# A change to a kernel

A Trainium2 kernel in Tile for eight cores. Each change is traced through the code before it is run; then its result is given, and at the end why.

## The inputs

From the reference program:

~~~python
kernel_name = 'mk_macaron_d1_jaxref_r4_5c4b86'
~~~

The reference program's inputs, by name, type and shape, before any split over the cores:

~~~text
L0_attn_x: bfloat16 [2, 2048, 256]
L0_attn_W_dq: bfloat16 [256, 64]
L0_attn_W_uq: bfloat16 [64, 256]
L0_attn_W_dkv: bfloat16 [256, 64]
L0_attn_W_uk: bfloat16 [64, 256]
L0_attn_W_uv: bfloat16 [64, 256]
L0_attn_W_o: bfloat16 [256, 256]
L0_ffn_wqkv: bfloat16 [2, 256, 1536]
L0_ffn_q_scale: bfloat16 [2, 64]
L0_ffn_k_scale: bfloat16 [2, 64]
L0_ffn_wo: bfloat16 [2, 512, 256]
L0_ffn_ln_g: bfloat16 [2, 256]
L0_ffn_ln_b: bfloat16 [2, 256]
L0_ffn_w1: bfloat16 [2, 256, 1364]
L0_ffn_b1: bfloat16 [2, 1364]
L0_ffn_w2: bfloat16 [2, 682, 256]
L0_ffn_b2: bfloat16 [2, 256]
~~~

## The kernel

This version passes the check below.

~~~python
import ml_dtypes
import numpy as np
import concourse.bass as bass
from concourse import mybir
A = mybir.ActivationFunctionType
O = mybir.AluOpType
X = mybir.AxisListType.X
F16 = mybir.dt.float16
F32 = mybir.dt.float32
BF = mybir.dt.bfloat16
GROUP = [list(range(8))]
T = 512
HALO = 128
NEG = -1.0e30
MSC = 64.0
def input_shard_spec():
    return {
        "L0_attn_x": ("core_a", ("core_b", "hbm"), None),
        "L0_attn_W_uq": (None, ("core_a", "core_b", "hbm")),
        "L0_attn_W_uk": (None, ("core_a", "core_b", "hbm")),
        "L0_attn_W_uv": (None, ("core_a", "core_b", "hbm")),
    }
def _tables():
    half = np.arange(32, dtype=np.float64) * 2
    inv = 1.0 / 10000.0 ** (half / 64)
    base = (half + 0.4 * 64) / (1.4 * 64)
    pos = np.arange(-HALO, T, dtype=np.float64)
    ang = pos[None] * inv[:, None]
    sc = base[:, None] ** ((pos[None] - 192) / 64)
    cq, sq = 8.0 * np.cos(ang) * sc, 8.0 * np.sin(ang) * sc
    ck, sk = np.cos(ang) / sc, np.sin(ang) / sc
    rep = lambda t: np.tile(t, (4, 1))
    rope = np.stack([rep(cq), rep(sq), rep(ck), rep(sk)], 1).astype(np.float32)
    eye = np.eye(128)
    kk, qq = np.arange(128)[:, None], np.arange(128)[None]
    tri = np.where(kk <= qq, 0.0, NEG)
    blk = np.kron(np.eye(4), np.ones((32, 32)))
    kbias = np.zeros((128, 1))
    kbias[16::32] = MSC
    mats = np.concatenate([m.astype(np.float64) for m in (eye, eye - 1 / 256, -np.ones((128, 128)) / 256, np.ones((128, 128)) / 256, blk, -eye / MSC, tri.T, tri, kbias)], 1)
    return rope.astype(np.float16), mats.astype(ml_dtypes.bfloat16)
class Net:
    def __init__(self, tc, ins, outs, P, PS):
        self.turns = {}
        self.pre = None
        self.tc, self.nc, self.ins, self.outs, self.P, self.PS = tc, tc.nc, ins, outs, P, PS
    def turn(self, key, n):
        c = self.turns.get(key, 0)
        self.turns[key] = c + 1
        return c % n
    def big(self, dt=F32, shape=None):
        t = f"big{self.turn('big', self.nbig)}"
        return self.PS.tile(shape or [128, 2, 512], dt, name=t, tag=t, bufs=1)
    def one(self, dt=F32, shape=None):
        t = f"one{self.turn('one', self.none)}"
        return self.PS.tile(shape or [128, 512], dt, name=t, tag=t, bufs=1)
    def tmp(self, shape, dt, tag, bufs=2):
        t = f"{tag}_{self.turn(tag, bufs)}"
        return self.P.tile(shape, dt, name=t, tag=t, bufs=1)
    def keep(self, shape, dt, name):
        return self.P.tile(shape, dt, name=name, tag=name, bufs=1)
    def after(self, inst, prev, why):
        self.tc.add_manual_dep(inst.ins, prev.ins.name, mybir.DependencyInfo(mybir.DependencyClass.NoSync, mybir.DependencyReason.DATA), reason=why)
    def setup(self):
        nc, ins, keep = self.nc, self.ins, self.keep
        rope, mats = _tables()
        nc.scalar.preload_act_table_set("natural_log_exp_and_others")
        xin = keep([128, 4, 256], BF, "xin")
        nc.sync.dma_start(out=xin[:], in_=ins["L0_attn_x"].rearrange("a (p t) d -> p (a t) d", p=128))
        self.xin = xin
        matb = keep([128, 1025], BF, "matb")
        mats_d = nc.inline_tensor(mats)
        nc.scalar.dma_start(out=matb[:], in_=mats_d[:, :])
        mat = lambda i: matb[:, 128 * i:128 * i + 128]
        self.eyeb, self.cen, self.mcen, self.var1, self.blk, self.meye = [mat(i) for i in range(6)]
        self.triq, self.trik = mat(6), mat(7)
        self.tri2 = matb[:, None, 768:1024].rearrange("p a (b c) -> p a b c", b=2).to_broadcast([128, 2, 2, 128])
        self.raw, self.wqkv, self.wqk = [], [], []
        wsrc = [ins["L0_ffn_wqkv"][l].rearrange("(k p) f -> p k f", p=128) for l in range(2)]
        self.raw = [self.tmp([128, 2, 1024], BF, "raw", 2) for l in range(2)]
        self.wqkv = [keep([128, 2, 512], BF, f"wv{l}") for l in range(2)]
        nc.sync.dma_start(out=self.raw[0][:], in_=wsrc[0][:, :, 0:1024])
        rows = keep([48, 128], BF, "rows")
        nc.gpsimd.memset(rows[:], 0.0)
        for n, r in (("L0_ffn_q_scale", 0), ("L0_ffn_k_scale", 4)):
            nc.gpsimd.dma_start(out=rows[r:r + 4, :].rearrange("r (j d) -> r j d", j=4), in_=ins[n].rearrange("l (h d) -> (l h) d", h=2)[:, None, :].to_broadcast([4, 4, 32]))
        for n, r in (("L0_ffn_ln_g", 8), ("L0_ffn_ln_b", 12), ("L0_ffn_b2", 16)):
            nc.gpsimd.dma_start(out=rows[r:r + 4, :], in_=ins[n].rearrange("l (k p) -> (l k) p", p=128))
        b1d = ins["L0_ffn_b1"]
        for l in range(2):
            for g in range(2):
                nc.gpsimd.dma_start(out=rows[20 + 11 * l + 5 * g:25 + 11 * l + 5 * g, :], in_=b1d[l, 682 * g:682 * g + 640].rearrange("(c p) -> c p", p=128))
            nc.gpsimd.dma_start(out=rows[30 + 11 * l:31 + 11 * l, :].rearrange("r (g f) -> r g f", g=2)[:, :, 0:42], in_=b1d[l:l + 1, :].rearrange("l (g f) -> l g f", g=2)[:, :, 640:682])
        ropef = keep([128, 4, HALO + T], F16, "ropef")
        rope_d = nc.inline_tensor(rope)
        nc.scalar.dma_start(out=ropef[:], in_=rope_d[:, :, :])
        self.ropef = ropef
        cst = keep([128, 4], F32, "cst")
        flag_d = nc.inline_tensor(np.tile(np.array([0, 1, 1, 1, 0, 1, 1, 1], np.float32)[:, None], (1, 128)))
        pid = nc.scalar.partition_id()
        nc.scalar.dma_start(out=cst[:, 3:4], in_=flag_d[bass.ds(pid, 1), :].rearrange("a p -> p a"))
        nc.vector.memset(cst[:, 1:2], 1e-5)
        nc.vector.memset(cst[:, 2:3], 1e-30)
        self.kbias, self.eps, self.tiny, self.flag = cst[:, 0:1], cst[:, 1:2], cst[:, 2:3], cst[:, 3:4]
        nc.scalar.dma_start(out=self.wqkv[0][:], in_=wsrc[0][:, :, 1024:1536])
        self.wo = [keep([128, 4, 256], BF, f"wo{l}") for l in range(2)]
        self.w2 = [keep([128, 6, 256], BF, f"w2{l}") for l in range(2)]
        self.w1, self.b1, self.w1b = [None, None], [None, None], [None, None]
        self.wqk, self.tab, self.tah = [None, None], [None, None], [None, None]
        self.load_ff(0, nc.sync)
        nc.sync.dma_start(out=self.raw[1][:], in_=wsrc[1][:, :, 0:1024])
        nc.scalar.dma_start(out=self.wqkv[1][:], in_=wsrc[1][:, :, 1024:1536])
        eye16 = keep([128, 128], F16, "eye16")
        nc.vector.tensor_copy(eye16[:], self.eyeb)
        self.eye16 = eye16[:]
        nc.vector.tensor_copy(cst[:, 0:1], matb[:, 1024:1025])
        self.x16 = keep([128, 2, 1 + HALO + T], F16, "x16")
        self.xm16 = keep([128, 2, 1 + T], F16, "xm16")
        self.r32 = keep([128, 2, T], F32, "r32")
        self.x32 = keep([128, 2, T], F32, "x32")
        self.QK = [keep([128, 2, 2, HALO + T], F16, f"QK{p}") for p in range(2)]
        self.vA = keep([128, 5, 8, 65], F16, "vA")
        nc.vector.memset(self.vA[:, 1:5, :, 64:65], 1.0)
        nc.vector.tensor_copy(self.vA[:, 0, :, 64:65], self.flag[:, None, :].to_broadcast([128, 8, 1]))
        self.hT = keep([128, 6, T], F16, "hT")
        nc.gpsimd.memset(self.hT[:, 5, :], 0.0)
        self.rls = keep([128, 16, 2, 4], F32, "rls")
        self.onesb = keep([128, 1], BF, "onesb")
        nc.vector.memset(self.onesb[:], 1.0)
        self.load_x()
        self.cols = keep([128, 48], F32, "cols")
        self.colb = keep([128, 48], BF, "colb")
        tp = self.one(BF, [128, 48])
        nc.tensor.transpose(tp[:], rows[:], self.eyeb[0:48, 0:48])
        nc.vector.tensor_copy(self.cols[:], tp[:])
        nc.vector.tensor_copy(self.colb[:], tp[:])
        self.b2 = lambda l, k: self.cols[:, 16 + 2 * l + k:17 + 2 * l + k]
        self.prep_qk(0)
    def prep_qk(self, l):
        nc, keep = self.nc, self.keep
        wp = keep([128, 2, 2, 2, 2, 128], BF, f"wqk{l}")
        for two in range(2):
            nc.vector.tensor_copy(wp[:].rearrange("p k w q t (h d) -> p (k w q) t h d", h=4)[:, :, two, :, :],
                                  self.raw[l][:].rearrange("p k (w h t d) -> p (k w) h t d", w=4, h=4, t=2)[:, :, :, two, :])
        eng = nc.vector if l == 0 else nc.gpsimd
        tab = keep([128, 2, 2, 2, T], F16, f"tab{l}")
        tah = keep([128, 2, 2, HALO], F16, f"tah{l}")
        for t in range(2):
            for h in range(2):
                cq, ck = self.cols[:, 2 * l + h:2 * l + h + 1], self.cols[:, 4 + 2 * l + h:5 + 2 * l + h]
                eng.tensor_scalar(tab[:, t, h, 0, :], self.ropef[:, t, HALO:], cq, None, op0=O.mult)
                eng.tensor_scalar(tab[:, t, h, 1, :], self.ropef[:, 2 + t, HALO:], ck, None, op0=O.mult)
                eng.tensor_scalar(tah[:, t, h, :], self.ropef[:, 2 + t, 0:HALO], ck, None, op0=O.mult)
        self.wqk[l], self.tab[l], self.tah[l] = wp, tab, tah
    def load_ff(self, l, eng):
        nc, ins = self.nc, self.ins
        self.w1b[l] = self.tmp([128, 2, 1364], BF, "w1b", 1)
        eng.dma_start(out=self.w1b[l][:], in_=ins["L0_ffn_w1"][l].rearrange("(k p) f -> p k f", p=128))
        eng.dma_start(out=self.wo[l][:], in_=ins["L0_ffn_wo"][l].rearrange("(k p) f -> p k f", p=128))
        nc.gpsimd.memset(self.w2[l][:, 5, :], 0.0)
        eng.dma_start(out=self.w2[l][:, 0:5, :], in_=ins["L0_ffn_w2"][l, 0:640].rearrange("(k p) f -> p k f", p=128))
        eng.dma_start(out=self.w2[l][0:42, 5, :], in_=ins["L0_ffn_w2"][l, 640:682])
    def prep_ff(self, l):
        nc, keep, w1b = self.nc, self.keep, self.w1b[l]
        w1 = keep([128, 2, 11, 128], F16, f"w1s{l}")
        w1p = keep([128, 2, 128], BF, f"w1p{l}")
        nc.gpsimd.memset(w1p[:], 0.0)
        for g in range(2):
            nc.gpsimd.tensor_copy(w1p[:, :, 64 * g:64 * g + 42], w1b[:, :, 682 * g + 640:682 * g + 682])
        for k in range(2):
            lg = self.cols[:, 8 + 2 * l + k:9 + 2 * l + k]
            nc.vector.tensor_scalar(w1[:, k, 0:10, :].rearrange("p (g c) f -> p g (c f)", g=2), w1b[:, k, :].rearrange("p (g f) -> p g f", g=2)[:, :, 0:640], lg, None, op0=O.mult)
            nc.vector.tensor_scalar(w1[:, k, 10, :], w1p[:, k, :], lg, None, op0=O.mult)
        pb = self.one()
        for c in range(11):
            for k in range(2):
                if c < 10:
                    o = 128 * c if c < 5 else 682 + 128 * (c - 5)
                    lh = w1b[:, k, o:o + 128]
                else:
                    lh = w1p[:, k, :]
                nc.tensor.matmul(pb[:, c:c + 1], lh, self.colb[:, 12 + 2 * l + k:13 + 2 * l + k], start=(k == 0), stop=(k == 1))
        b1 = keep([128, 11], F32, f"b1{l}")
        nc.vector.tensor_tensor(b1[:], pb[:, 0:11], self.cols[:, 20 + 11 * l:31 + 11 * l], op=O.add)
        self.w1[l], self.b1[l] = w1, b1
    def load_mla(self):
        nc, ins, keep = self.nc, self.ins, self.keep
        wd = keep([128, 2, 128], BF, "wd")
        nc.sync.dma_start(out=wd[:, :, 0:64], in_=ins["L0_attn_W_dq"].rearrange("(k p) f -> p k f", p=128))
        nc.sync.dma_start(out=wd[:, :, 64:128], in_=ins["L0_attn_W_dkv"].rearrange("(k p) f -> p k f", p=128))
        wu = keep([128, 2, 64], BF, "wu")
        wuv = keep([128, 2, 32], BF, "wuv")
        nc.gpsimd.memset(wu[:], 0.0)
        nc.gpsimd.memset(wuv[:], 0.0)
        for h in range(2):
            nc.sync.dma_start(out=wu[0:64, h, 32 * h:32 * h + 16], in_=ins["L0_attn_W_uq"][:, 16 * h:16 * h + 16])
        nc.sync.dma_start(out=wu[64:128, 0, :].rearrange("p (h d) -> p h d", h=2)[:, :, 0:16], in_=ins["L0_attn_W_uk"].rearrange("p (h d) -> p h d", h=2))
        nc.sync.dma_start(out=wuv[64:128, :, 0:16], in_=ins["L0_attn_W_uv"].rearrange("p (h d) -> p h d", h=2))
        nc.gpsimd.tensor_scalar(wu[0:64], wu[0:64], 0.25, None, op0=O.mult)
        woA = keep([128, 2, 256], BF, "woA")
        nc.sync.dma_start(out=woA[:], in_=ins["L0_attn_W_o"].rearrange("(k p) f -> p k f", p=128))
        eye32 = keep([128, 128], F32, "eye32")
        nc.gpsimd.tensor_copy(eye32[:], self.eyeb)
        self.wd, self.wu, self.wuv, self.woA, self.eye32 = wd, wu, wuv, woA, eye32[:]
    def norm(self, src, w):
        nc = self.nc
        xc = self.big()[:, :, 0:w]
        for k in range(2):
            nc.tensor.matmul(xc[:, k, :], self.cen, src(k), start=True, stop=False)
            nc.tensor.matmul(xc[:, k, :], self.mcen, src(1 - k), start=False, stop=True)
        sq = self.tmp([128, 2, w], BF, "sq")
        nc.scalar.activation(sq[:], xc, A.Square)
        va = self.one(shape=[128, w])
        for k in range(2):
            nc.tensor.matmul(va[:], self.var1, sq[:, k, :], start=(k == 0), stop=(k == 1))
        rs = self.tmp([128, w], F32, "rs")
        ln = nc.scalar.activation(rs[:], va[:], A.Ln, bias=self.eps)
        if self.pre is not None:
            self.after(ln, self.pre, "table set ahead of the norm")
        last = nc.scalar.activation(rs[:], rs[:], A.Exp, scale=-0.5)
        return xc, rs, last
    def normed(self, src, out, w):
        xc, rs, last = self.norm(src, w)
        self.nc.vector.tensor_tensor(out, xc, rs[:, None, :].to_broadcast([128, 2, w]), op=O.mult)
        return last
    def halo_exchange(self):
        nc, tc = self.nc, self.tc
        send = self.tmp([128, 2, 129], F16, "hsend")
        nc.gpsimd.tensor_copy(send[:], self.r32[:, :, T - 129:T])
        ev = self.tmp([128, 8, 2, 129], F16, "hev", 1)
        with tc.collective(replica_groups=GROUP, shared_outs=[ev[:]], sems=1) as cc:
            (recv,) = cc.sems
            cc.remote_dma_broadcast_einops(ev[:], send[:], remote_sem=recv, repeat="R p k f -> S p R k f")
            cc.wait_inc(recv, 16, acquire=[ev[:]])
        slot = (nc.gpsimd.partition_id() + 7) % 8
        nc.gpsimd.tensor_scalar(self.x16[:, :, 0:129], ev[:, bass.ds(slot, 1), :, :].rearrange("p a k f -> p (a k) f"), self.flag, None, op0=O.mult)
    def col_exchange(self):
        nc, tc = self.nc, self.tc
        send = self.tmp([128, 2], F16, "csend")
        nc.vector.tensor_copy(send[:], self.r32[:, 1, T - 1:T].to_broadcast([128, 2]))
        ev = self.tmp([128, 8, 2], F16, "cev")
        with tc.collective(replica_groups=GROUP, shared_outs=[ev[:]], sems=1) as cc:
            (recv,) = cc.sems
            cc.remote_dma_broadcast_einops(ev[:], send[:], remote_sem=recv, repeat="R p f -> S p R f")
            cc.wait_inc(recv, 16, acquire=[ev[:]])
        slot = (nc.gpsimd.partition_id() + 7) % 8
        nc.gpsimd.tensor_scalar(self.xm16[:, 1, 0:1], ev[:, bass.ds(slot, 1), 0:1].rearrange("p a f -> p (a f)"), self.flag, None, op0=O.mult)
    def rope(self, ps, w, cos, sin, dst, eng):
        nc = self.nc
        raw = self.tmp([128, 2, w], F16, "rawqk", 3)
        nc.scalar.activation(raw[:], ps, A.Copy)
        sq = self.tmp([128, 2, w], BF, "sq")
        nc.vector.tensor_tensor(sq[:], raw[:], raw[:], op=O.mult)
        ss = self.one(shape=[128, w])
        for h in range(2):
            nc.tensor.matmul(ss[:], self.blk, sq[:, h, :], start=(h == 0), stop=(h == 1))
        rn = self.tmp([128, w], F32, "rs")
        nc.scalar.activation(rn[:], ss[:], A.Ln, bias=self.tiny)
        nc.scalar.activation(rn[:], rn[:], A.Exp, scale=-0.5)
        qn = self.tmp([128, 2, w], F16, "qn")
        nc.vector.scalar_tensor_tensor(qn[:], rn[:, None, :].to_broadcast([128, 2, w]), 1e12, raw[:], op0=O.min, op1=O.mult)
        m1 = self.tmp([128, 2, w], F16, "m1")
        m2 = self.tmp([128, 2, w], F16, "m2")
        v = lambda t: t[:].rearrange("p h (g n) -> p h g n", g=2)
        nc.vector.tensor_tensor(v(m1), v(qn), cos, op=O.mult)
        eng.tensor_tensor(v(m2), v(qn), sin, op=O.mult)
        dst(0, v(m1)[:, 0], v(m2)[:, 1], O.subtract)
        dst(1, v(m1)[:, 1], v(m2)[:, 0], O.add)
    def qk_w(self, l, which, p, half, k):
        return self.wqk[l][:, k, which, p, half, :]
    def xcols(self, k, lo, n):
        c = 129 + lo - k
        return self.x16[:, k, c:c + n]
    def proj(self, l, p, hf):
        nc, o = self.nc, 256 * hf
        ps = self.big()
        for h in range(2):
            for qk in range(2):
                for k in range(2):
                    nc.tensor.matmul(ps[:, h, 256 * qk:256 * qk + 256], self.qk_w(l, qk, p, h, k), self.xcols(k, o, 256), start=(k == 0), stop=(k == 1))
        tab = self.tab[l]
        def dst(h, a, b, op):
            nc.vector.tensor_tensor(self.QK[p][:, h, :, HALO + o:HALO + o + 256], a, b, op=op)
        self.rope(ps[:], 512, tab[:, 0, :, :, o:o + 256], tab[:, 1, :, :, o:o + 256], dst, nc.vector)
    def proj_halo(self, l):
        nc = self.nc
        ps = self.one(shape=[128, 2, 256])
        for h in range(2):
            for p in range(2):
                for k in range(2):
                    nc.tensor.matmul(ps[:, h, 128 * p:128 * p + 128], self.qk_w(l, 1, p, h, k), self.xcols(k, -HALO, HALO), start=(k == 0), stop=(k == 1))
        tah = self.tah[l]
        def dst(h, a, b, op):
            for p in range(2):
                nc.vector.tensor_tensor(self.QK[p][:, h, 1, 0:HALO], a[:, p, :], b[:, p, :], op=op)
        bc = lambda t: tah[:, t, :, None, :].to_broadcast([128, 2, 2, HALO])
        self.rope(ps[:], 256, bc(0), bc(1), dst, nc.vector)
    def layer(self, l):
        nc = self.nc
        self.oT = self.tmp([128, 4, T], F16, "oT", 1)
        self.pr = {}
        self.vproj(l, 4)
        self.proj(l, 0, 1)
        self.proj(l, 0, 0)
        self.vproj(l, 3)
        self.proj(l, 1, 1)
        self.proj(l, 1, 0)
        self.scores(1, 0, 0)
        self.vproj(l, 2)
        self.scores(1, 0, 1)
        self.proj_halo(l)
        self.scores(1, 1, 0)
        self.vproj(l, 1)
        self.scores(1, 1, 1)
        self.vproj(l, 0)
        self.scores(0, 0, 0)
        self.mix(1, 0)
        self.scores(0, 0, 1)
        self.mix(1, 1)
        self.scores(0, 1, 0)
        self.wo_half(l, 1)
        self.scores(0, 1, 1)
        self.col_exchange()
        self.mix(0, 0)
        if self.w1[l] is None:
            self.prep_ff(l)
        self.mix(0, 1)
        h16 = [None, None]
        spans = ((0, 257), (257, T))
        a, b = spans[1]
        h16[1] = self.tmp([128, 2, b - a], F16, "h16")
        last = self.normed(lambda k: self.xm16[:, k, 1 - k + a:1 - k + b], h16[1][:], b - a)
        self.wo_half(l, 0)
        self.feed(l, *spans[1], h16[1], last)
        a, b = spans[0]
        h16[0] = self.tmp([128, 2, b - a], F16, "h16")
        last = self.normed(lambda k: self.xm16[:, k, 1 - k + a:1 - k + b], h16[0][:], b - a)
        self.feed_out(l, *spans[1])
        if l == 0:
            self.halo_exchange()
        self.feed(l, *spans[0], h16[0], last)
        self.feed_out(l, *spans[0])
        if l == 0 and self.wqk[1] is None:
            self.prep_qk(1)
            self.load_ff(1, nc.sync)
            self.load_mla()
    def wo_half(self, l, hf):
        nc, sl = self.nc, slice(256 * hf, 256 * hf + 256)
        wo = self.one(shape=[128, 2, 256])
        for m in (1, 0):
            for k in range(4):
                nc.tensor.matmul(wo[:, m, :], self.wo[l][:, k, 128 * m:128 * m + 128], self.oT[:, k, sl], start=(k == 0), stop=(k == 3))
        nc.vector.tensor_tensor(self.r32[:, :, sl], wo[:], self.r32[:, :, sl], op=O.add)
        nc.scalar.activation(self.xm16[:, :, 1 + 256 * hf:257 + 256 * hf], self.r32[:, :, sl], A.Copy)
    def feed(self, l, a, b, h16, prev):
        nc, sl, b1, n = self.nc, slice(a, b), self.b1[l], b - a
        mm = lambda c, out: [nc.tensor.matmul(out, self.w1[l][:, k, c, :], h16[:, k, :], start=(k == 0), stop=(k == 1)) for k in range(2)]
        gelus = []
        for c in (10, 0, 1, 2, 3, 4):
            gg = self.tmp([128, 257], F16, "gg", 3)[:, 0:n]
            if c == 10:
                pa = self.one()[:, 0:n]
                mm(10, pa)
                g = nc.scalar.activation(gg[0:42, :], pa[64:106, :], A.Gelu, bias=b1[64:106, 10:11])
                nc.vector.scalar_tensor_tensor(self.hT[0:42, 5, sl], pa[0:42, :], b1[0:42, 10:11], gg[0:42, :], op0=O.add, op1=O.mult)
            else:
                if c % 2:
                    pg, pa = self.one()[:, 0:n], self.one()[:, 0:n]
                else:
                    ps = self.big()[:, :, 0:n]
                    pg, pa = ps[:, 1, :], ps[:, 0, :]
                mm(5 + c, pg)
                mm(c, pa)
                g = nc.scalar.activation(gg, pg, A.Gelu, bias=b1[:, 5 + c:6 + c])
                nc.vector.scalar_tensor_tensor(self.hT[:, c, sl], pa, b1[:, c:c + 1], gg, op0=O.add, op1=O.mult)
            self.after(g, prev, "gelu after the other table set")
            gelus.append(g)
        pre = nc.scalar.preload_act_table_set("natural_log_exp_and_others")
        for g in gelus:
            self.after(pre, g, "table set after the last gelu")
        self.pre = pre
    def feed_out(self, l, a, b):
        nc, sl, n = self.nc, slice(a, b), b - a
        y = self.big()[:, :, 0:n]
        for m in range(2):
            for k in range(6):
                nc.tensor.matmul(y[:, m, :], self.w2[l][:, k, 128 * m:128 * m + 128], self.hT[:, k, sl], start=(k == 0), stop=(k == 5))
            nc.vector.scalar_tensor_tensor(self.r32[:, m, sl], y[:, m, :], self.b2(l, m), self.r32[:, m, sl], op0=O.add, op1=O.add)
        if l == 0:
            nc.scalar.activation(self.own16()[:, :, sl], self.r32[:, :, sl], A.Copy)
        else:
            nc.vector.scalar_tensor_tensor(self.x32[:, :, sl], self.r32[:, :, sl], 0.5, self.x32[:, :, sl], op0=O.mult, op1=O.add)
    def vproj(self, l, t):
        nc = self.nc
        ps = self.one()
        for k in range(2):
            nc.tensor.matmul(ps[:], self.xcols(k, 128 * (t - 1), 128), self.wqkv[l][:, k, :], start=(k == 0), stop=(k == 1))
        nc.scalar.activation(self.vA[:, t, :, 0:64], ps[:].rearrange("p (h d) -> p h d", h=8), A.Copy)
    def scores(self, hf, p, jj):
        nc, i0 = self.nc, 2 * hf
        s = self.big()
        for j in range(2):
            nc.tensor.matmul(s[:, j, :].rearrange("p (a b c) -> p a b c", a=2, b=2), self.eyeb, self.tri2, start=True, stop=True, skip_group_check=True)
        for kt, i, c, n in ((i0, i0, 0, 128), (i0 + 1, i0, 128, 256), (i0 + 2, i0 + 1, 384, 128)):
            for h in range(2):
                for j in range(2):
                    r = slice(64 * jj + 32 * j, 64 * jj + 32 * j + 32)
                    nc.tensor.matmul(s[:, j, c:c + n], self.QK[p][r, h, 1, 128 * kt:128 * kt + 128],
                                     self.QK[p][r, h, 0, HALO + 128 * i:HALO + 128 * i + n], start=False, stop=True, skip_group_check=True)
        if self.safe:
            for j in range(2):
                for qi in range(2):
                    self.subtract_max(s, j, qi, slice(64 * jj + 32 * j, 64 * jj + 32 * j + 32), i0 + qi, p)
        pr = self.tmp([128, 4, 2, 128], BF, "probs", 7)
        nc.scalar.activation(pr[:].rearrange("p a b c -> p (a b c)"), s[:].rearrange("p a b -> p (a b)"), A.Exp)
        self.pr[hf, 2 * p + jj] = pr
    def subtract_max(self, s, j, qi, r, i, p):
        nc, QK = self.nc, self.QK[p]
        sq = self.one(shape=[128, 256])
        for kt in range(2):
            nc.tensor.matmul(sq[:, 128 * kt:128 * kt + 128], self.eyeb, self.triq if kt else self.trik, start=True, stop=True, skip_group_check=True)
        for h in range(2):
            nc.tensor.matmul(sq[:], QK[r, h, 0, HALO + 128 * i:HALO + 128 * i + 128], QK[r, h, 1, 128 * i:128 * i + 256], start=False, stop=True, skip_group_check=True)
        m = self.tmp([128, 1], F32, "lmax", 2)
        nc.vector.tensor_reduce(m[:], sq[:], axis=X, op=O.max)
        neg = self.tmp([128, 128], BF, "lneg", 2)
        nc.vector.tensor_scalar(neg[:], m[:].to_broadcast([128, 128]), -1.0, None, op0=O.mult)
        for kt in range(2):
            c = 256 * qi + 128 * kt
            nc.tensor.matmul(s[:, j, c:c + 128], neg[:], self.eyeb, start=False, stop=True, skip_group_check=True)
    def mix(self, hf, qi):
        nc, i0 = self.nc, 2 * hf
        o = self.big()
        for h in range(8):
            pr = self.pr[hf, h // 2]
            ov = o[:, h // 4, 65 * (h % 4):65 * (h % 4) + 65]
            for kt in range(2):
                nc.tensor.matmul(ov, pr[:, 2 * (h % 2) + qi, kt, :], self.vA[:, i0 + qi + kt, h, :], start=(kt == 0), stop=(kt == 1))
        rl = self.rls[:, self.nmix]
        self.nmix += 1
        og = o[:, :, 0:260].rearrange("p b (h d) -> p b h d", h=4)
        nc.vector.reciprocal(rl, og[:, :, :, 64])
        ot = self.tmp([128, 2, 4, 64], F16, "o16")
        nc.vector.tensor_tensor(ot[:], og[:, :, :, 0:64], rl[:, :, :, None].to_broadcast([128, 2, 4, 64]), op=O.mult)
        tp = self.one(F16, [128, 4, 128])
        for k in range(4):
            nc.tensor.transpose(tp[:, k, :], ot[:].rearrange("p b h d -> p (b h d)")[:, 128 * k:128 * k + 128], self.eye16)
        i = i0 + qi
        nc.vector.tensor_copy(self.oT[:, :, 128 * i:128 * i + 128], tp[:])
    def own16(self):
        return self.x16[:, :, 129:129 + T]
    def ffn(self):
        nc = self.nc
        t16 = self.tmp([128, 2, T], F16, "QT0", 1)
        nc.scalar.activation(t16[:], self.x32[:], A.Copy)
        for hf in (1, 0):
            sl = slice(256 * hf, 256 * hf + 256)
            xc, rs, _ = self.norm(lambda k: t16[:, k, sl], 256)
            nc.vector.tensor_tensor(self.r32[:, :, sl], xc, rs[:, None, :].to_broadcast([128, 2, 256]), op=O.mult)
            nc.scalar.activation(self.own16()[:, :, sl], self.r32[:, :, sl], A.Copy)
            if hf == 1:
                self.halo_exchange()
        for l in range(2):
            self.layer(l)
    def mla(self):
        nc, tc = self.nc, self.tc
        wide = self.tmp([128, 2, 8, 256], F16, "wide", 1)
        call = [wide[:, 0], wide[:, 1]]
        for hf in (1, 0):
            sl = slice(256 * hf, 256 * hf + 256)
            x1 = self.tmp([128, 2, 256], F16, "t16", 2)
            nc.scalar.activation(x1[:], self.x32[:, :, sl], A.Copy)
            y = self.tmp([128, 2, 256], F16, "h16")
            self.normed(lambda k: x1[:, k, :], y[:], 256)
            cp = self.one(shape=[128, 256])
            for k in range(2):
                nc.tensor.matmul(cp[:], self.wd[:, k, :], y[:, k, :], start=(k == 0), stop=(k == 1))
            c16 = self.tmp([128, 256], F16, "c16")
            nc.scalar.activation(c16[:], cp[:], A.Copy)
            with tc.collective(replica_groups=GROUP, shared_outs=[call[hf]], sems=1) as cc:
                (recv,) = cc.sems
                cc.remote_dma_broadcast_einops(call[hf], c16[:], remote_sem=recv, repeat="R p f -> S p R f")
                cc.wait_inc(recv, 16, acquire=[call[hf]])
        self.QT = QT = [self.tmp([128, 2048], F16, "QT0", 1), self.tmp([128, 2048], F16, "oT", 1)]
        self.KT = KT = self.keep([128, 2048], F16, "KT")
        self.VT = VT = self.keep([128, 2, 16, 64], BF, "VT")
        wuv = self.wuv[:].rearrange("p h d -> p (h d)")
        for hf in (1, 0):
            for qb in range(4):
                sl = slice(512 * qb + 256 * hf, 512 * qb + 256 * hf + 256)
                qs = self.big()
                for b in range(2):
                    src = call[hf][:, 4 * b + qb, :]
                    nc.tensor.matmul(qs[64 * b:64 * b + 64, 1, 0:256], self.wu[64:128, 0, :], src[64:128], start=True, stop=True, skip_group_check=True)
                    for h in range(2):
                        nc.tensor.matmul(qs[64 * b:64 * b + 64, 0, 256 * h:256 * h + 256], self.wu[0:64, h, :], src[0:64], start=True, stop=True, skip_group_check=True)
                nc.scalar.activation(KT[:, sl], qs[:, 1, 0:256], A.Identity, bias=self.kbias)
                nc.vector.tensor_copy(QT[0][:, sl], qs[:, 0, 0:256])
                nc.scalar.activation(QT[1][:, sl], qs[:, 0, 256:512], A.Copy)
            for b in range(2):
                pv = self.one()
                for n in range(8):
                    nc.tensor.matmul(pv[:, 64 * n:64 * n + 64], call[hf][64:128, 4 * b + n // 2, 128 * (n % 2):128 * (n % 2) + 128], wuv[64:128, :], start=True, stop=True, skip_group_check=True)
                nc.vector.tensor_copy(VT[:, b].rearrange("p (q h t) d -> p h q t d", q=4, h=2)[:, hf], pv[:].rearrange("p (q t d) -> p q t d", q=4, t=2))
        nc.gpsimd.memset(VT[:].rearrange("p b t (h d) -> p (b t h) d", h=2)[:, :, 16:17], 1.0)
        self.mp = [self.keep([128, 2, 4, 32], BF, f"mp{i}") for i in range(4)]
        for t in self.mp:
            nc.gpsimd.memset(t[:], 0.0)
        self.osend = osend = self.keep([128, 8, 4, 32], F16, "osend")
        work = []
        order = [2, 4, 6, 7, 5, 3, 1, 0]
        for t in range(9):
            p1 = self.mla_max(order[t], t) if t < 8 else []
            p2 = self.mla_out(order[t - 1]) if t else []
            n = max(len(p1), len(p2))
            for i in range(n):
                for lst in (p2, p1):
                    for f in lst[len(lst) * i // n:len(lst) * (i + 1) // n]:
                        f()
        orecv = self.tmp([128, 4, 256], F16, "m1", 2)
        od = self.tmp([128, 8, 4, 32], F16, "m2", 2)
        with tc.collective(replica_groups=GROUP, shared_outs=[od[:]], sems=1) as cc:
            (recv,) = cc.sems
            cc.remote_dma_broadcast_einops(od[:], osend[:], remote_sem=recv, rearrange="R p S t d -> S p R t d")
            cc.wait_inc(recv, 16, acquire=[od[:]])
        nc.vector.tensor_copy(orecv[:].rearrange("p t (r d) -> p r t d", r=8), od[:])
        oT = self.tmp([128, 2, T], F16, "QT0", 1)
        for k in range(2):
            tp = self.one(F16, [128, 512])
            for t in range(4):
                nc.tensor.transpose(tp[:, 128 * t:128 * t + 128], orecv[:, t, 128 * k:128 * k + 128], self.eye16)
            nc.scalar.activation(oT[:, k, :], tp[:], A.Copy)
        ps = self.big()
        for m in range(2):
            for k in range(2):
                nc.tensor.matmul(ps[:, m, :], self.woA[:, k, 128 * m:128 * m + 128], oT[:, k, :], start=(k == 0), stop=(k == 1))
        nc.vector.tensor_tensor(self.x32[:], ps[:], self.x32[:], op=O.add)
    def mla_max(self, qb, turn):
        nc, QT, KT = self.nc, self.QT, self.KT
        steps = []
        for i in (2 * qb, 2 * qb + 1):
            nkb = i // 4 + 1
            mx = self.tmp([128, 4, 4], F32, "mx", 3)
            mp = self.mp[2 * (turn % 2) + i % 2]
            def scores(kb, g2, i=i, nkb=nkb, mx=mx):
                w = 512 if kb < nkb - 1 else 128 * (i % 4 + 1)
                s = [self.one(), self.one()]
                for j in range(2):
                    r = slice(64 * j, 64 * j + 64)
                    nc.tensor.matmul(s[j][:, 0:w], QT[g2][r, 128 * i:128 * i + 128], KT[r, 512 * kb:512 * kb + w], start=True, stop=True, skip_group_check=True)
                if kb == nkb - 1:
                    for j in range(2):
                        nc.tensor.matmul(s[j][:, w - 128:w], self.eyeb, self.triq, start=False, stop=True, skip_group_check=True)
                for j in range(2):
                    nc.vector.tensor_reduce(mx[:, 2 * g2 + j, kb:kb + 1], s[j][:, 0:w], axis=X, op=O.max)
            def fold(nkb=nkb, mx=mx, mp=mp):
                for h in range(2):
                    nc.vector.tensor_reduce(mp[:, h, h::2, 16:17], mx[:, 2 * h:2 * h + 2, 0:nkb], axis=X, op=O.max)
            steps += [lambda kb=kb, g2=g2, f=scores: f(kb, g2) for kb in range(nkb) for g2 in range(2)]
            steps.append(fold)
        def augment():
            q = slice(256 * qb, 256 * qb + 256)
            for h in range(2):
                qa = self.one(shape=[128, 256])
                nc.tensor.matmul(qa[:], self.eye16, QT[h][:, q], start=True, stop=True, skip_group_check=True)
                for t in range(2):
                    nc.tensor.matmul(qa[:, 128 * t:128 * t + 128], self.mp[2 * (turn % 2) + t][:, h].rearrange("p a b -> p (a b)"), self.meye, start=False, stop=True, skip_group_check=True)
                nc.scalar.activation(QT[h][:, q], qa[:], A.Copy)
        steps.append(augment)
        return steps
    def mla_out(self, qb):
        nc, QT, KT, VT = self.nc, self.QT, self.KT, self.VT
        last = qb
        state = {}
        def probs(m, g2):
            s = self.big()
            w = 512 if m < last else 384
            for kk in range(2):
                kt = 2 * m + kk
                lo = 0 if m < last or kk == 0 else 128
                for j in range(2):
                    r = slice(64 * j, 64 * j + 64)
                    nc.tensor.matmul(s[:, j, 256 * kk:256 * kk + 256 - lo], KT[r, 128 * kt:128 * kt + 128], QT[g2][r, 256 * qb + lo:256 * qb + 256], start=True, stop=True, skip_group_check=True)
                if m == last:
                    for j in range(2):
                        nc.tensor.matmul(s[:, j, 256 * kk:256 * kk + 128], self.eyeb, self.trik, start=False, stop=True, skip_group_check=True)
            pr = self.tmp([128, 2, 512], BF, "probs", 7)
            nc.scalar.activation(pr[:, :, 0:w], s[:, :, 0:w], A.Exp)
            state[m, g2] = pr
        def values(m, g2):
            if "ov" not in state:
                state["ov"] = self.PS.tile([128, 256], F32, name="acc", tag="acc", bufs=1)
            ov = state["ov"]
            pr = state[m, g2]
            for kk in range(2):
                kt = 2 * m + kk
                lo = 0 if m < last or kk == 0 else 128
                for j in range(2):
                    g = 2 * j + g2
                    nc.tensor.matmul(ov[32 * g:32 * g + 32, lo:256], VT[:, j, kt, 32 * g2:32 * g2 + 32], pr[:, j, 256 * kk:256 * kk + 256 - lo], start=(kt == 0), stop=True, skip_group_check=True)
        def finish():
            of = self.tmp([128, 256], F32, "of", 1)
            nc.scalar.activation(of[:], state["ov"][:], A.Copy)
            tp = self.one(shape=[128, 2, 4, 32])
            for t in range(2):
                nc.tensor.transpose(tp[:, t, :, :].rearrange("p g d -> p (g d)"), of[:, 128 * t:128 * t + 128], self.eye32)
            rl = self.tmp([128, 2, 4], F32, "rl2")
            nc.vector.reciprocal(rl[:], tp[:, :, :, 16])
            qb2, t0 = qb // 2, 2 * (qb % 2)
            for b in range(2):
                dst = self.osend[:, 4 * b + qb2, t0:t0 + 2, :].rearrange("p t (h d) -> p t h d", h=2)
                nc.vector.tensor_tensor(dst, tp[:, :, 2 * b:2 * b + 2, 0:16], rl[:, :, 2 * b:2 * b + 2, None].to_broadcast([128, 2, 2, 16]), op=O.mult)
        units = [(m, g2) for m in range(last + 1) for g2 in range(2)]
        steps = []
        for n, u in enumerate(units):
            steps.append(lambda u=u: probs(*u))
            if n >= 2:
                steps.append(lambda u=units[n - 2]: values(*u))
        for u in units[-2:]:
            steps.append(lambda u=u: values(*u))
        steps.append(finish)
        return steps
    def finish(self):
        nc, tc = self.nc, self.tc
        zt = self.tmp([128, 1026], BF, "zt", 1)
        z = self.tmp([128, 2, T], BF, "m2", 2)
        nc.scalar.activation(z[:], self.x32[:], A.Copy)
        if not self.safe:
            lim = self.tmp([128, 4], F32, "lim", 1)
            allr = self.rls[:].rearrange("p n a b -> p (n a b)")
            nc.vector.tensor_reduce(lim[:, 0:1], allr, axis=X, op=O.max)
            nc.vector.tensor_reduce(lim[:, 1:2], allr, axis=X, op=O.min)
            nc.vector.tensor_scalar(lim[:, 2:3], lim[:, 0:1], 2.0 ** 64, None, op0=O.is_gt)
            nc.vector.tensor_scalar(lim[:, 3:4], lim[:, 1:2], 2.0 ** -100, None, op0=O.is_lt)
            nc.vector.tensor_copy(zt[:, 1024:1026], lim[:, 2:4])
        else:
            nc.vector.memset(zt[:, 1024:1026], 0.0)
        for t in range(4):
            tp = self.one(BF, [128, 256])
            for k in range(2):
                nc.tensor.transpose(tp[:, 128 * k:128 * k + 128], z[:, k, t::4], self.eyeb)
            nc.vector.tensor_copy(zt[:, 256 * t:256 * t + 256], tp[:])
        every = self.tmp([128, 8, 1026], BF, "wide", 1)
        with tc.collective(replica_groups=GROUP, shared_outs=[every[:]], sems=1) as cc:
            (recv,) = cc.sems
            cc.remote_dma_broadcast_einops(every[:], zt[:], remote_sem=recv, repeat="R p f -> S p R f")
            cc.wait_inc(recv, 16, acquire=[every[:]])
        nc.sync.dma_start(out=self.outs[0].rearrange("a (s p t) d -> p (a s) (t d)", p=128, t=4), in_=every[:, :, 0:1024])
        if not self.safe:
            bad = self.tmp([128, 1], BF, "bad", 1)
            nc.vector.tensor_reduce(bad[:], every[:, :, 1024:1026], axis=mybir.AxisListType.XY, op=O.max)
            tot = self.one(shape=[128, 1])
            nc.tensor.matmul(tot[0:1, :], bad[:], self.onesb[:, 0:1], start=True, stop=True)
            self.verdict = self.tmp([1, 1], mybir.dt.int32, "verdict", 1)
            nc.vector.tensor_copy(self.verdict[:], tot[0:1, :])
    def load_x(self):
        nc = self.nc
        tp = self.big(BF, [128, 2, 512])
        for t in range(4):
            for k in range(2):
                nc.tensor.transpose(tp[:, k, 128 * t:128 * t + 128], self.xin[:, t, 128 * k:128 * k + 128], self.eyeb)
        nc.vector.tensor_copy(self.x32[:].rearrange("p k (n t) -> p k t n", t=4), tp[:].rearrange("p k (t n) -> p k t n", t=4))
def kernel(tc, ins, outs):
    with tc.sbuf_pool(name="sb", bufs=1) as P:
        n = Net(tc, ins, outs, P, None)
        def stage(name, nbig, none, *fs):
            with tc.psum_pool(name=name, bufs=1) as PS:
                n.PS, n.nbig, n.none = PS, nbig, none
                for f in fs:
                    f()
        def again():
            n.safe, n.nmix = True, 0
            stage("ps3", 2, 4, n.load_x, n.ffn)
            stage("ps4", 2, 3, n.mla)
            stage("ps5", 2, 4, n.ffn, n.finish)
        n.safe, n.nmix = False, 0
        stage("ps0", 2, 4, n.setup, n.ffn)
        stage("ps1", 2, 3, n.mla)
        stage("ps2", 2, 4, n.ffn, n.finish)
        unsafe = tc.nc.values_load(n.verdict[:], min_val=0, max_val=128)
        with tc.If(unsafe > 0):
            again()
~~~

## The check

Each version is built for the chip and then run in the instruction-level simulator with its race detector on. The run must end, and the outputs must be finite and agree with the reference within bounds. A version can fail by a data race, a semaphore race, a deadlock, NaN or inf, wrong values, a read of memory that it has not written, or a refusal by the build. The simulator fills memory that was never written with NaN and refuses most reads of bytes that still belong to an earlier tile. Tile gives a tile its slot at its first write; tiles of one tag take their slots in the order in which the code first writes them, while other ready work may be reordered; a deadlock over slots is found when the kernel is built.

## Change 1, to the kernel above

~~~diff
--- before.py
+++ after.py
@@ -451,11 +451,11 @@
         return self.x16[:, :, 129:129 + T]
     def ffn(self):
         nc = self.nc
-        t16 = self.tmp([128, 2, T], F16, "QT0", 1)
-        nc.scalar.activation(t16[:], self.x32[:], A.Copy)
         for hf in (1, 0):
             sl = slice(256 * hf, 256 * hf + 256)
-            xc, rs, _ = self.norm(lambda k: t16[:, k, sl], 256)
+            t16 = self.tmp([128, 2, 256], F16, "t16", 2)
+            nc.scalar.activation(t16[:], self.x32[:, :, sl], A.Copy)
+            xc, rs, _ = self.norm(lambda k: t16[:, k, :], 256)
             nc.vector.tensor_tensor(self.r32[:, :, sl], xc, rs[:, None, :].to_broadcast([128, 2, 256]), op=O.mult)
             nc.scalar.activation(self.own16()[:, :, sl], self.r32[:, :, sl], A.Copy)
             if hf == 1:
@@ -485,8 +485,8 @@
         self.KT = KT = self.keep([128, 2048], F16, "KT")
         self.VT = VT = self.keep([128, 2, 16, 64], BF, "VT")
         wuv = self.wuv[:].rearrange("p h d -> p (h d)")
-        for hf in (1, 0):
-            for qb in range(4):
+        def qk_round(qb):
+            for hf in (1, 0):
                 sl = slice(512 * qb + 256 * hf, 512 * qb + 256 * hf + 256)
                 qs = self.big()
                 for b in range(2):
@@ -497,44 +497,55 @@
                 nc.scalar.activation(KT[:, sl], qs[:, 1, 0:256], A.Identity, bias=self.kbias)
                 nc.vector.tensor_copy(QT[0][:, sl], qs[:, 0, 0:256])
                 nc.scalar.activation(QT[1][:, sl], qs[:, 0, 256:512], A.Copy)
-            for b in range(2):
-                pv = self.one()
-                for n in range(8):
-                    nc.tensor.matmul(pv[:, 64 * n:64 * n + 64], call[hf][64:128, 4 * b + n // 2, 128 * (n % 2):128 * (n % 2) + 128], wuv[64:128, :], start=True, stop=True, skip_group_check=True)
-                nc.vector.tensor_copy(VT[:, b].rearrange("p (q h t) d -> p h q t d", q=4, h=2)[:, hf], pv[:].rearrange("p (q t d) -> p q t d", q=4, t=2))
-        nc.gpsimd.memset(VT[:].rearrange("p b t (h d) -> p (b t h) d", h=2)[:, :, 16:17], 1.0)
+        def v_round(hf, b):
+            pv = self.one()
+            for n in range(8):
+                nc.tensor.matmul(pv[:, 64 * n:64 * n + 64], call[hf][64:128, 4 * b + n // 2, 128 * (n % 2):128 * (n % 2) + 128], wuv[64:128, :], start=True, stop=True, skip_group_check=True)
+            nc.vector.tensor_copy(VT[:, b].rearrange("p (q h t) d -> p h q t d", q=4, h=2)[:, hf], pv[:].rearrange("p (q t d) -> p q t d", q=4, t=2))
         self.mp = [self.keep([128, 2, 4, 32], BF, f"mp{i}") for i in range(4)]
         for t in self.mp:
             nc.gpsimd.memset(t[:], 0.0)
         self.osend = osend = self.keep([128, 8, 4, 32], F16, "osend")
-        work = []
         order = [2, 4, 6, 7, 5, 3, 1, 0]
-        for t in range(9):
-            p1 = self.mla_max(order[t], t) if t < 8 else []
-            p2 = self.mla_out(order[t - 1]) if t else []
-            n = max(len(p1), len(p2))
+        def weave(*lists):
+            n = max(len(x) for x in lists)
             for i in range(n):
-                for lst in (p2, p1):
-                    for f in lst[len(lst) * i // n:len(lst) * (i + 1) // n]:
+                for x in lists:
+                    for f in x[len(x) * i // n:len(x) * (i + 1) // n]:
                         f()
+        qk_round(0)
+        qk_round(1)
+        rest = [lambda: qk_round(2)] + [lambda hf=hf, b=b: v_round(hf, b) for hf in (1, 0) for b in range(2)] + [lambda: qk_round(3)]
+        weave(self.mla_max(order[0], 0), rest)
+        nc.gpsimd.memset(VT[:].rearrange("p b t (h d) -> p (b t h) d", h=2)[:, :, 16:17], 1.0)
+        for t in range(1, 9):
+            weave(self.mla_out(order[t - 1]), self.mla_max(order[t], t) if t < 8 else [])
         orecv = self.tmp([128, 4, 256], F16, "m1", 2)
         od = self.tmp([128, 8, 4, 32], F16, "m2", 2)
         with tc.collective(replica_groups=GROUP, shared_outs=[od[:]], sems=1) as cc:
             (recv,) = cc.sems
             cc.remote_dma_broadcast_einops(od[:], osend[:], remote_sem=recv, rearrange="R p S t d -> S p R t d")
             cc.wait_inc(recv, 16, acquire=[od[:]])
-        nc.vector.tensor_copy(orecv[:].rearrange("p t (r d) -> p r t d", r=8), od[:])
-        oT = self.tmp([128, 2, T], F16, "QT0", 1)
-        for k in range(2):
-            tp = self.one(F16, [128, 512])
-            for t in range(4):
-                nc.tensor.transpose(tp[:, 128 * t:128 * t + 128], orecv[:, t, 128 * k:128 * k + 128], self.eye16)
-            nc.scalar.activation(oT[:, k, :], tp[:], A.Copy)
-        ps = self.big()
-        for m in range(2):
+        for hf in (1, 0):
+            sl = slice(256 * hf, 256 * hf + 256)
+            ts = slice(2 * hf, 2 * hf + 2)
+            (nc.vector.tensor_copy if hf else nc.gpsimd.tensor_copy)(orecv[:, ts].rearrange("p t (r d) -> p r t d", r=8), od[:, :, ts])
+            tp = self.one(F16, [128, 2, 256])
             for k in range(2):
-                nc.tensor.matmul(ps[:, m, :], self.woA[:, k, 128 * m:128 * m + 128], oT[:, k, :], start=(k == 0), stop=(k == 1))
-        nc.vector.tensor_tensor(self.x32[:], ps[:], self.x32[:], op=O.add)
+                for t in range(2):
+                    nc.tensor.transpose(tp[:, k, 128 * t:128 * t + 128], orecv[:, 2 * hf + t, 128 * k:128 * k + 128], self.eye16)
+            oT = self.tmp([128, 2, 256], F16, "t16", 2)
+            nc.scalar.activation(oT[:], tp[:], A.Copy)
+            ps = self.one(shape=[128, 2, 256])
+            for m in range(2):
+                for k in range(2):
+                    nc.tensor.matmul(ps[:, m, :], self.woA[:, k, 128 * m:128 * m + 128], oT[:, k, :], start=(k == 0), stop=(k == 1))
+            nc.vector.tensor_tensor(self.x32[:, :, sl], ps[:], self.x32[:, :, sl], op=O.add)
+    def half_masks(self, outs, tri):
+        for f in range(2):
+            for j in range(2):
+                r = slice(64 * (j ^ f), 64 * (j ^ f) + 64)
+                self.nc.tensor.matmul(outs[j], self.eyeb[r, :], tri[r, :], start=False, stop=True, skip_group_check=True)
     def mla_max(self, qb, turn):
         nc, QT, KT = self.nc, self.QT, self.KT
         steps = []
@@ -549,8 +560,7 @@
                     r = slice(64 * j, 64 * j + 64)
                     nc.tensor.matmul(s[j][:, 0:w], QT[g2][r, 128 * i:128 * i + 128], KT[r, 512 * kb:512 * kb + w], start=True, stop=True, skip_group_check=True)
                 if kb == nkb - 1:
-                    for j in range(2):
-                        nc.tensor.matmul(s[j][:, w - 128:w], self.eyeb, self.triq, start=False, stop=True, skip_group_check=True)
+                    self.half_masks([s[j][:, w - 128:w] for j in range(2)], self.triq)
                 for j in range(2):
                     nc.vector.tensor_reduce(mx[:, 2 * g2 + j, kb:kb + 1], s[j][:, 0:w], axis=X, op=O.max)
             def fold(nkb=nkb, mx=mx, mp=mp):
@@ -582,8 +592,7 @@
                     r = slice(64 * j, 64 * j + 64)
                     nc.tensor.matmul(s[:, j, 256 * kk:256 * kk + 256 - lo], KT[r, 128 * kt:128 * kt + 128], QT[g2][r, 256 * qb + lo:256 * qb + 256], start=True, stop=True, skip_group_check=True)
                 if m == last:
-                    for j in range(2):
-                        nc.tensor.matmul(s[:, j, 256 * kk:256 * kk + 128], self.eyeb, self.trik, start=False, stop=True, skip_group_check=True)
+                    self.half_masks([s[:, j, 256 * kk:256 * kk + 128] for j in range(2)], self.trik)
             pr = self.tmp([128, 2, 512], BF, "probs", 7)
             nc.scalar.activation(pr[:, :, 0:w], s[:, :, 0:w], A.Exp)
             state[m, g2] = pr
~~~

### Trace

1. The diff, hunk by hunk.
 - `ffn`: the whole-width `t16` on tag `QT0` becomes a [128,2,256] tile per half, on `t16_0`/`t16_1`.
 - `mla`: the projections become `qk_round(qb)` and `v_round(hf, b)`. Four of these units are woven into `mla_max(2, 0)`, along with two more. The ones memset of `VT` moves behind that weave.
 - `mla` tail: `orecv`, the transposes, `oT`, the output product and the `x32` add are done per half. `oT` moves to tag `t16`, `ps` becomes a `one` tile, and one copy goes to GpSimd.
 - `half_masks`: each K=128 mask matmul becomes two K=64 matmuls, in `mla_max` and in `probs`.

2. `ffn`, two trips. At hf=1 the Copy writes `t16` from `x32[:, :, 256:512]`, and `norm` reads `t16[:, k, :]` at width 256. At hf=0 the columns are 0:256. `t16` is rebound, but `norm` calls its lambda before returning, so each half reads its own tile. Every `t16` user passes bufs=2 and shape [128,2,256] F16, 1024 bytes. The tag already existed in `mla`, so SBUF does not grow. Each tile is fully written before its first read.

3. Does `mla_max(2, 0)` read `QT` or `KT` columns not yet written? For qb=2, i is 4 and 5, so nkb = 2. The keys reach at most column 512 + 256 = 768, and the queries are columns 512:768. `qk_round(0)` writes 0:512 and `qk_round(1)` writes 512:1024, both ahead of the weave. The augment step rewrites `QT` 512:768 only, while `qk_round(2)` and `(3)` write 1024:2048. At t=1, `mla_max(4)` needs keys up to 1280 and queries 1024:1280, which round 2 wrote. At t=2, qb=6 needs round 3, also emitted by then.

4. Does the weave run every unit once? `mla_max(2)` has (4+1)·2+1 = 11 steps and `rest` has 1+4+1 = 6. With n=11 the bounds `6*i//11` go 0,0,1,1,2,2,3,3,4,4,5,6, which covers all six. `v_round` binds hf and b as defaults. At t=8 the second list is empty, and its slices are empty while n comes from `mla_out`. `mla_out` still goes first in each pair, as before.

5. `VT`: the four `v_round` calls write all 64 columns for each (hf, b), columns 16 and 48 included. The memset of those columns to 1.0 follows in program order, so Tile orders it after the DVE copies. The first `values` belongs to t=1 and comes later still. No reader can see the copied zero in column 16 under that dependency.

6. PSUM in `ps1`: two `big` of two banks, three `one`, and `acc` make 4+3+1 = 8 banks. `mla_max` scores hold two `one` tiles and release them after the reduces. `v_round` holds one and ends in its copy. No unit holds a `one` tile while asking for a fourth, so the round robin does not close a cycle. `qk_round` uses `big`, which nothing else in that weave uses.

7. Tail. `od` is [128,8,4,32]. For hf=1, `ts` is 2:4, so input and output are both viewed as [128,8,2,32]. The hf=0 copy runs on GpSimd, with SBUF on both sides, which is legal. The transposes read `orecv[:, 2*hf+t, ...]`, exactly the slices just copied. `tp` is F16 [128,2,256], 1024 bytes, with runs of 128 starting on 4-byte boundaries. `ps` is [128,2,256] F32, one bank. At m=1 start=True clears bits for the whole bank, but m=0 has finished its two-matmul group, and the Trainium skill's PSUM page says only bits are cleared, not data. Columns 256:512 then accumulate their own two terms. The add covers each half of `x32` once.

8. Values of `half_masks`. At f=0, outs[0] gets rows 0:64 and outs[1] rows 64:128; at f=1 they swap. The identity rows put `tri` on output rows in r and zero on the rest, so the two sum to the full mask. The scores with start=True wrote those columns, so the bits are set and start=False adds. In `probs` on the last m, kk=1 clears bits of bank j only after the kk=0 mask is complete. For kk=1, lo=128 and width is 128, matching columns 256:384.

9. Can two row tiles write one bank together? The PE sequence is (rows 0, bank 0), (64, bank 1), (64, bank 0), (0, bank 1), each N=128. The PSUM page warns that different row tiles may not access one bank at the same time, and that software must keep them apart. The dangerous pairs are (0, b0) against (64, b0), and (64, b1) against (0, b1). The first pair has (64, b1) between. The tensor page states that matmuls start and end in program order, so (0, b0) ends no later than (64, b1), and (64, b0) needs the same rows as (64, b1) and streams behind it. In the second pair no instruction on rows 0 stands before (0, b1) after (64, b1). However (0, b1) cannot start before (64, b0), which itself follows (64, b1) on rows 64.

10. Edges of that block. The preceding scores are (0, b0), (64, b1), each on the same row tile as the f=0 mask into its bank. After the kk=0 mask, kk=1 scores are (0, b0) behind (0, b1), with (64, b0) two places earlier and of equal length to (0, b1). Then (64, b1) follows with (0, b1) two places earlier. It starts no earlier than (0, b0), which streams after (0, b1) on rows 0. So the alternation separates same-bank writes in time. No semaphore does it: Tile gives two TensorE instructions queue order only. A detector that demands a semaphore between row tiles would report B; the printed lines do not show how it judges this.

11. Weighing. The dataflow, slots, shapes and mask values hold. The riskiest new access is the f=1 matmul into a bank that the other row tile just wrote. `r = slice(64 * (j ^ f), 64 * (j ^ f) + 64)` closes it by putting a same-rows matmul in front, given in-order start and end. The forecast is a pass, with a PSUM bank conflict between row tiles as the main alternative.

Verdict before the run: it passes the check (chance of passing: 60 in 100).

### Result

The version failed with a data race.

~~~text
concourse.bass_interp.WorkerRaceCondition: Worker process crashed during simulation: 1 (exit code 1), 2 (exit code 1), 3 (exit code 1), 4 (exit code 1), 5 (exit code 1), 6 (exit code 1), 7 (exit code 1), 8 (exit code 1)
Worker 1 raised bass_rust.PsumBankConflict: PSUM bank conflict (core 0): PE WRITE(one2_1683) and the earlier PE WRITE(one2_1683) both use PSUM bank 6, partitions 0-31, and nothing orders them: the earlier instruction is PE instruction #1650 and engine PE is only synchronized with PE instructions through #1630. PSUM collision: two Tensor Engine matmuls from different row tiles (stationary operands at SBUF partitions 0 and 64, tiling mode 64x128) write the same PSUM bank quadrant (partitions 0-127 and 0-127) without ordering. The PE array runs different row tiles of one tiling mode concurrently; [cut]
Prior Instruction I-1687 :  PE Matmult out=[dt.float32@one2_1683_set:[[512, 128], [1, 128]]] in=[dt.bfloat16@matb_103_set+768:[[1025, 64], [1, 128]], dt.bfloat16@matb_103_set:[[1025, 64], [1, 128]]] start_tensor_calc=False stop_tensor_calc=True tile_size=(64, 128) tile_position=(0, 0) ldweights=False  layer=timed_kernel
Current Instruction I-1689 :  PE Matmult out=[dt.float32@one2_1683_set:[[512, 128], [1, 128]]] in=[dt.bfloat16@matb_103_set+66368:[[1025, 64], [1, 128]], dt.bfloat16@matb_103_set+65600:[[1025, 64], [1, 128]]] start_tensor_calc=False stop_tensor_calc=True tile_size=(64, 128) tile_position=(64, 0) ldweights=False  update:S[PE_88]+=3 layer=timed_kernel
Prior Instruction Traceback:
File "kernel.py", line 687, in kernel
stage("ps1", 2, 3, n.mla)
File "kernel.py", line 679, in stage
f()
File "kernel.py", line 519, in mla
weave(self.mla_max(order[0], 0), rest)
File "kernel.py
~~~

## Trying a fix

Step 9 names this pair but closes it with queue order. Both writes go to `one2_1683`, bank 6. Prior I-1687, PE instruction #1650, uses tile (0, 0) and `matb` offset 768: f=0, j=0 with `self.triq`. Current I-1689 uses tile (64, 0), offsets 66368 = 64*1025 + 768 and 65600 = 64*1025: f=1, j=0. PE is synchronized only through #1630, and the interposed matmul into the other bank orders nothing. The change's `r = slice(64 * (j ^ f), ...)` sets this off, in `probs` too. A repair must keep bank j on row tile 64*j. The mask's diagonal 64-blocks are equal, and each row half holds a NEG block: `triq[0:64, 64:128]`, `trik[64:128, 0:64]`. Three 64x64 pieces per bank therefore suffice, K=64 stays, and mending the helper serves both callers.

~~~diff
--- before.py
+++ after.py
@@ -543,8 +543,11 @@
             nc.vector.tensor_tensor(self.x32[:, :, sl], ps[:], self.x32[:, :, sl], op=O.add)
     def half_masks(self, outs, tri):
-        for f in range(2):
+        half = [slice(0, 64), slice(64, 128)]
+        low = int(tri is self.trik)
+        for a, c in ((0, 0), (1, 1), (low, 1 - low)):
             for j in range(2):
-                r = slice(64 * (j ^ f), 64 * (j ^ f) + 64)
-                self.nc.tensor.matmul(outs[j], self.eyeb[r, :], tri[r, :], start=False, stop=True, skip_group_check=True)
+                r = half[j]
+                src = tri[r, r] if a == c else (self.trik if j else self.triq)[r, half[1 - j]]
+                self.nc.tensor.matmul(outs[j][half[a], half[c]], self.eyeb[r, r], src, start=False, stop=True, skip_group_check=True)
     def mla_max(self, qb, turn):
         nc, QT, KT = self.nc, self.QT, self.KT
~~~

Scores and masks of bank j now both use row tile 64*j, so no bank is written from two row tiles without synchronization. The three pieces cover every NEG entry once, and no SBUF is added. The 64x64 form, with output halves crossed against row halves, already occurs in `qk_round`. The new risks are the mix of 64x128 and 64x64 modes in one bank, and a later fault in the tail that the first run never reached. A pass is likely. Chance of passing: 80 in 100.

The patched version passed the check.

The run confirms that keeping bank j on row tile 64*j clears the report, and the check reported no other conflict; the patched version was not run on a chip. It cures the fault rather than quieting the check: no bank gets a mask piece from a second row tile without synchronization. K=64 stays. It gives up the two full-width products per bank, so `half_masks` now issues six 64x64 matmuls instead of four. The callers needed no edit. The try's "must" is too strong: one K=128 mask matmul per bank, as in the version before the change, also passes, but it gives up K=64.

## Why change 1 failed

The rule that decides the case is in the message and on the PSUM page: different row tiles may not access one bank at the same time, and software must keep them apart. Tile adds only queue order between two TensorE instructions, and PE was not synchronized as far as the earlier write.

Before the change each mask was one K=128 matmul over all rows, so no second row tile of the 64-row mode wrote without synchronization into a bank that the K=64 scores had written.

On a chip, the page measures this kind of pair as error 1004 at four or more fp32 columns per matmul; these write 128. Whether the interleaved matmul would keep this pair apart in time is not run, so harm is possible but not settled.

The trace in hindsight. Steps 9 and 10 found the right place and then closed it on timing. In-order start and end do not give separation: the tensor page shows matmuls on distinct row groups starting about 4 ns apart and running together. Step 9 needed same-row matmuls to write strictly one after the other, which was assumed, and the PSUM page asks software for synchronization.

Step 10 stated that "No semaphore does it" and that a detector which demands one would report B, yet step 11 says that the `r = slice(...)` line "closes it". That line causes the two row tiles. The message rejects queue order as a guard.

Step 10 used the same reasoning for the kk=0 masks against the kk=1 scores in `probs`, equally unsupported. Step 8 leans on it too, where it says that kk=1 clears the bits "only after the kk=0 mask is complete": the last mask piece of each bank came from the other row tile, and nothing but queue order stood between it and that clear. The patched version needs no timing argument there either, because scores and masks of bank j share one row tile.

To carry over. When a K=128 matmul is split into K=64 pieces at partitions 0 and 64, check that no two matmuls from different row tiles, the pieces and the K=64 matmuls around them alike, write the same quadrant of one PSUM bank without synchronization; a same-row matmul issued between them is not a guard the checker accepts.
